# A change to a kernel

A Trainium2 kernel in raw Bass. Each change is traced through the code before it is run; then its result is given, and at the end why.

## The inputs

From the reference program:

~~~python
kernel_name = 'mk_flamingo_gated_d4_seqx_r4_675da3'
~~~

The reference program's inputs, by name, type and shape:

~~~text
x: float32 [8, 112, 512]
ctx_2048: float32 [8, 375, 512]
itok_BxS_0_1023: int32 [8, 112]
mask_BxSx4224_bf0: bool [8, 112, 1056]
g_xattn: float32 [4]
g_ffn: float32 [4]
L0_xattn_W_kvc: float32 [512, 128]
L0_xattn_W_dq: float32 [512, 192]
L0_xattn_W_uq: float32 [192, 2048]
L0_xattn_W_qr: float32 [192, 1024]
L0_xattn_W_uk: float32 [128, 2048]
L0_xattn_W_kr: float32 [128, 64]
L0_xattn_W_uv: float32 [128, 2048]
L0_xattn_W_o: float32 [2048, 512]
L0_ffn_wa: float32 [512, 16]
L0_ffn_rg: float32 [16, 512, 256]
L0_ffn_rgb: float32 [16, 256]
L0_ffn_rw1: float32 [16, 512, 256]
L0_ffn_rb1: float32 [16, 256]
L0_ffn_rw2: float32 [16, 256, 512]
L0_ffn_rb2: float32 [16, 512]
L0_ffn_sg: float32 [2, 512, 256]
L0_ffn_sgb: float32 [2, 256]
L0_ffn_sw1: float32 [2, 512, 256]
L0_ffn_sb1: float32 [2, 256]
L0_ffn_sw2: float32 [2, 256, 512]
L0_ffn_sb2: float32 [2, 512]
L1_xattn_Wq: float32 [512, 512]
L1_xattn_bq: float32 [512]
L1_xattn_Wk: float32 [512, 512]
L1_xattn_bk: float32 [512]
L1_xattn_Wv: float32 [512, 512]
L1_xattn_bv: float32 [512]
L1_xattn_Wo: float32 [512, 512]
L1_xattn_bo: float32 [512]
L1_ffn_gate_w: float32 [16, 512]
L1_ffn_w_gate: float32 [16, 512, 352]
L1_ffn_w_up: float32 [16, 512, 352]
L1_ffn_w_down: float32 [16, 352, 512]
L1_ffn_sw_gate: float32 [512, 704]
L1_ffn_sw_up: float32 [512, 704]
L1_ffn_sw_down: float32 [704, 512]
L2_xattn_decay: float32 []
L2_xattn_W_in: float32 [512, 512]
L2_xattn_b_in: float32 [512]
L2_xattn_W_out: float32 [512, 512]
L2_xattn_b_out: float32 [512]
L2_xattn_gamma: float32 [512]
L2_xattn_beta: float32 [512]
L2_ffn_gate_w: float32 [16, 512]
L2_ffn_w13: float32 [16, 704, 512]
L2_ffn_w2: float32 [16, 512, 352]
L2_ffn_sw13: float32 [1408, 512]
L2_ffn_sw2: float32 [512, 704]
L3_xattn_wq: float32 [512, 512]
L3_xattn_wk: float32 [512, 512]
L3_xattn_wv: float32 [512, 512]
L3_xattn_wo: float32 [512, 512]
L3_ffn_w1: float32 [1365, 512]
L3_ffn_w3: float32 [1365, 512]
L3_ffn_w2: float32 [512, 1365]
~~~

## The kernel

This version passes the check below. Parts that the changes do not touch are left out, as marked.

~~~python
from contextlib import ExitStack
import numpy as np
import concourse.bass as bass
from concourse import mybir
F32 = mybir.dt.float32
F32R = mybir.dt.float32r
I32 = mybir.dt.int32
U32 = mybir.dt.uint32
ALU = mybir.AluOpType
ACT = mybir.ActivationFunctionType
AX_X = mybir.AxisListType.X
B, TOK, D = 8, 112, 512
# ... lines 13 to 30 left out
BLK = 128
def most_blocks(top_k):
    return (E + (NT * top_k - top_k) // BLK + 1) // 2 * 2
# ... lines 34 to 38 left out
class Chip:
    def __init__(self, nc, ctx):
# ... lines 41 to 50 left out
        self.before = sb("before", [TOK, TOK])
# ... lines 52 to 59 left out
        self.slot_tokens = sb("slot_tokens", [BLK, MAX_BLOCKS], U32)
# ... lines 61 to 75 left out
        self.banks = ctx.enter_context(nc.psum_tensor("bank", [128, 8, 512], F32))
        self.bank = [self.banks[:, i, :] for i in range(8)]
# ... lines 78 to 207 left out
def router_stage(nc, s, name, top_k, layer, softmax, eps, shared, ring, capacity=None):
    NB = most_blocks(top_k)
    width, func, biases = shared.width, shared.func, shared.biases
    chunks = chunks_of(width)
    FC = len(chunks)
    PIECES = 2 * FC
    with ExitStack() as ctx:
        def sb(n, shape, dt=F32):
            return ctx.enter_context(nc.sbuf_tensor(f"{name}_{n}", shape, dt))
        (exp_done, step, hot_done, rank_done, rows_stored, ranks_read, split, ones_made, listed,
         tokens_ready, chosen_ids, g_done, u_done, act_done, h_done, y_done, y_added, extra, own_added, gates_ready, gT_done,
         gT_copied) = s.sems(
            name, "exp_done", "step", "hot_done", "rank_done", "rows_stored", "ranks_read",
            "split", "ones_made", "listed", "tokens_ready", "chosen_ids", "g_done", "u_done", "act_done", "h_done", "y_done",
# ... lines 222 to 224 left out
        hT = sb("hT", [128, FC, NT])
        slot_all = sb("slot_all", [TOK, top_k, B])
        slot_i = sb("slot_i", [TOK, top_k, B], U32)
        in_block = sb("in_block", [TOK, top_k, B])
        start_of = sb("start_of", [TOK, top_k, B])
        at_place = sb("at_place", [TOK, 2, B // 2, BLK], F32R)
        in_blocks = sb("in_blocks", [TOK, B // 2, NB])
        token_in = sb("token_in", [TOK, 2, B // 2, NB], F32R)
        if biases:
            bg, bu = sb("bg", [128, FC]), sb("bu", [128, FC])
# ... lines 235 to 244 left out
        top = s.weights
        top_i = sb("top_i", [TOK, B, 8], U32)
        top_f = sb("top_f", [TOK, B, 8])
        wsum = sb("wsum", [TOK, B])
        winv = sb("winv", [TOK, B])
        hot = sb("hot", [TOK, top_k, B, E])
        part = sb("part", [TOK, B, E])
        mix = sb("mix", [TOK, B, E]) if biases else None
        chosen = sb("chosen", [TOK, B, E])
        running = sb("running", [TOK, B + 1, E])
        kept = sb("kept", [TOK, B, E])
        place = sb("place", [TOK, B, E])
        kept_k = sb("kept_k", [TOK, B])
        counts = sb("counts", [TOK, E])
        over_t = sb("over_t", [TOK, E, 7])
        blocks = sb("blocks", [TOK, E])
        upto = sb("upto", [TOK, E])
        first = sb("first", [TOK, E])
        first_slot = sb("first_slot", [TOK, E])
        at = sb("at", [1, NB, E])
        expert = sb("expert", [1, NB])
        parity = sb("parity", [1, NB])
        field = sb("field", [1, NB])
        pairs = sb("pairs", [1, NB // 2])
        pair_count = sb("pair_count", [1, 1])
        logits = logits_of(s)
        ranks = s.bank[5][0:TOK, 0:B * E]
        rank = ranks.rearrange("p (b e) -> p b e", b=B)
        counted = s.bank[5][0:TOK, B * E:B * E + E]
        block = ctx.enter_context(nc.Block())
        @block.sync
        def _(sp):
            sp.dma_start(s.xn_rows.rearrange("(b p) d -> p b d", p=TOK), s.xn[:, :, :]).then_inc(rows_stored, 16)
            if biases:
                sp.dma_start(bg[:, :], biases[0][:, E, :]).then_inc(extra, 16)
                sp.dma_start(bu[:, :], biases[1][:, E, :]).then_inc(extra, 16)
                sp.dma_start(bd[:, :], biases[2]).then_inc(extra, 16)
            load_shared(sp, shared, 1)
            ring.load_first(sp)
            sp.wait_ge(rows_stored, 16)
        @block.gpsimd
        def _(pool):
            pool.wait_ge(s.cleared, 16 * CLEARS)
            pool.wait_ge(tokens_ready, 1)
            for v in range(2):
                pool.tensor_copy(ring.ids[:, v:v + 1], s.slot_tokens[:, v:v + 1]).then_inc(chosen_ids, 1)
            pool.wait_ge(rows_stored, 16)
            for v in range(2):
                pool.wait_ge(chosen_ids, v + 1)
                pool.indirect_dma_start(ring.xg[:, v, :], None, s.xn_rows,
                                        bass.IndirectOffsetOnAxis(ap=ring.ids[:, v:v + 1], axis=0))\
                    .then_inc(ring.xg_loaded[v], 16)
        @block.tensor
        def _(pe):
            def gate_up(q, between=None):
                half, (f0, fn) = q // FC, chunks[q % FC]
                if q >= 2:
                    pe.wait_ge(h_done, q - 1)
                for weight, out, done in ((wg, s.bank[2 * (q % 2)], g_done), (wu, s.bank[2 * (q % 2) + 1], u_done)):
                    if between and weight is wu:
                        between()
                    for k in range(KD):
                        mm = pe.matmul(out[0:fn, 0:HALF], weight[:, k, f0:f0 + fn],
                                       s.xnT[:, k, half * HALF:(half + 1) * HALF], start=(k == 0), stop=(k == KD - 1))
                    mm.then_inc(done, 1)
            def ranks_and_counts():
                pe.wait_ge(hot_done, 1)
                pe.matmul(counted, s.ones[0:TOK, 0:TOK], running[:, B, :], start=True, stop=True)
                pe.matmul(ranks, s.ones[0:TOK, 0:TOK], running[:, 0:B, :].rearrange("p b e -> p (b e)"),
                          start=True, stop=False)
                pe.matmul(ranks, s.before[:, :], chosen[:, :, :].rearrange("p b e -> p (b e)"),
                          start=False, stop=True).then_inc(rank_done, 1)
            pe.wait_ge(shared.loaded[0], 16 * 4)
            gate_up(0)
            gate_up(1, between=ranks_and_counts)
            gate_up(2)
            gate_up(3)
            if biases:
                pe.wait_ge(gates_ready, 1)
                for b in range(B):
# ... lines 325 to 349 stand in the diff
                    pe.matmul(out, gT[:, b * TOK:(b + 1) * TOK], bd[:, :], start=True, stop=False)
                for c, (f0, fn) in enumerate(chunks):
# ... lines 352 to 357 stand in the diff
                act.wait_ge(step, 3)
                act.activation(expd[:, :, :], shifted[:, :, :], ACT.Exp).then_inc(exp_done, 1)
            else:
                act.activation(expd[:, :, :], logits, ACT.Exp, scale=-1.0).then_inc(exp_done, 1)
            if biases:
                act.wait_ge(extra, 48)
            for q in range(PIECES):
                f0, fn = chunks[q % FC]
                act.wait_ge(g_done, q + 1)
                if q >= 2:
                    act.wait_ge(h_done, q - 1)
                kind = dict(bias=bg[0:fn, q % FC:q % FC + 1]) if biases else {}
                act.activation(acted[0:fn, q % 2, :], s.bank[2 * (q % 2)][0:fn, 0:HALF], func, **kind).then_inc(act_done, 1)
            if biases:
                act.wait_ge(gT_done, 1)
                for i in range(2):
                    act.activation(gT[:, i * HALF:(i + 1) * HALF], s.bank[6 + i][0:E + 2, 0:HALF], ACT.Copy)\
                       .then_inc(gT_copied, 1)
        @block.vector
        def _(dve):
            chain = [0]
            def then(instruction):
                chain[0] += 1
                instruction.then_inc(step, 1)
                dve.wait_ge(step, chain[0])
            def over(ap):
                return ap.unsqueeze(2).to_broadcast([TOK, B, E])
            def each_tile(ap):
                return ap.unsqueeze(1).to_broadcast([TOK, B, E])
            def hidden(q):
                half, c, (f0, fn) = q // FC, q % FC, chunks[q % FC]
                dve.wait_ge(u_done, q + 1)
                dve.wait_ge(act_done, q + 1)
                out = hT[0:fn, c, half * HALF:(half + 1) * HALF]
                up = s.bank[2 * (q % 2) + 1][0:fn, 0:HALF]
                if biases:
                    dve.scalar_tensor_tensor(out=out, in0=up, scalar=bu[0:fn, c:c + 1], in1=acted[0:fn, q % 2, :],
                                             op0=ALU.add, op1=ALU.mult).then_inc(h_done, 1)
                else:
                    dve.tensor_tensor(out, up, acted[0:fn, q % 2, :], ALU.mult).then_inc(h_done, 1)
            then(dve.memset(running[:, 0, :], 0.0))
            if softmax:
                then(dve.tensor_reduce(lmax[:, :], logits, AX_X, ALU.max))
                then(dve.tensor_tensor(shifted[:, :, :], logits, over(lmax[:, :]), ALU.subtract))
                dve.wait_ge(exp_done, 1)
                then(dve.tensor_reduce(esum[:, :], expd[:, :, :], AX_X, ALU.add))
                then(dve.reciprocal(einv[:, :], esum[:, :]))
                then(dve.tensor_tensor(scores[:, :, :], expd[:, :, :], over(einv[:, :]), ALU.mult))
            else:
                dve.wait_ge(exp_done, 1)
                then(dve.tensor_scalar(denom[:, :, :], expd[:, :, :], 1.0, None, ALU.add))
                then(dve.reciprocal(scores[:, :, :], denom[:, :, :]))
            for b in range(B):
                op = dve.max(top[:, b, :], scores[:, b, :])
            then(op)
            for b in range(B):
                op = dve.max_index(top_i[:, b, :], top[:, b, :], scores[:, b, :])
            then(op)
            then(dve.tensor_copy(top_f[:, :, :], top_i[:, :, :]))
            for k in range(top_k):
                op = dve.tensor_tensor(hot[:, k, :, :], each_tile(s.expert_ids[:, :]), over(top_f[:, :, k]), ALU.is_equal)
            then(op)
            then(dve.tensor_tensor(chosen[:, :, :], hot[:, 0, :, :], hot[:, 1, :, :], ALU.add))
            for k in range(2, top_k):
                then(dve.tensor_tensor(chosen[:, :, :], chosen[:, :, :], hot[:, k, :, :], ALU.add))
            for b in range(B):
                then(dve.tensor_tensor(running[:, b + 1, :], running[:, b, :], chosen[:, b, :], ALU.add))
            dve.sem_inc(hot_done, 1)
            then(dve.tensor_reduce(wsum[:, :], top[:, :, 0:top_k], AX_X, ALU.add))
            if eps:
                then(dve.tensor_scalar(wsum[:, :], wsum[:, :], eps, None, ALU.add))
            then(dve.reciprocal(winv[:, :], wsum[:, :]))
            then(dve.tensor_tensor(top[:, :, 0:top_k], top[:, :, 0:top_k],
                                   winv[:, :].unsqueeze(2).to_broadcast([TOK, B, top_k]), ALU.mult))
            if biases:
                dve.wait_ge(extra, 48)
            hidden(0)
            if biases:
                then(dve.tensor_tensor(mix[:, :, :], hot[:, 0, :, :], over(top[:, :, 0]), ALU.mult))
                for k in range(1, top_k):
                    then(dve.tensor_tensor(part[:, :, :], hot[:, k, :, :], over(top[:, :, k]), ALU.mult))
                    then(dve.tensor_tensor(mix[:, :, :], mix[:, :, :], part[:, :, :], ALU.add))
                dve.tensor_copy(gates[:, E:E + 2, :], s.ones[0:TOK, 0:2 * B].rearrange("p (u b) -> p u b", u=2))
                dve.tensor_copy(gates[:, 0:E, :].rearrange("p e b -> p b e"), mix[:, :, :]).then_inc(gates_ready, 1)
            then(dve.tensor_scalar(top[:, :, 0:top_k], top[:, :, 0:top_k], s.tanh_g[0:TOK, 4 + layer:5 + layer], None,
                                   ALU.mult))
            dve.wait_ge(rank_done, 1)
            if capacity:
                then(dve.tensor_scalar(kept[:, :, :], rank, float(capacity), None, ALU.is_lt))
                then(dve.tensor_scalar(counts[:, :], counted, float(capacity), None, ALU.min))
                then(dve.tensor_scalar(place[:, :, :], rank, float(capacity - 1), None, ALU.min))
            else:
                then(dve.tensor_copy(counts[:, :], counted))
                then(dve.tensor_copy(place[:, :, :], rank))
            dve.sem_inc(ranks_read, 1)
            then(dve.tensor_tensor(over_t[:, :, :], counts[:, :].unsqueeze(2).to_broadcast([TOK, E, 7]),
                                   s.thresholds[:, :].unsqueeze(1).to_broadcast([TOK, E, 7]), ALU.is_gt))
            then(dve.tensor_reduce(blocks[:, :], over_t[:, :, :], AX_X, ALU.add))
            then(dve.tensor_tensor_scan(upto[:, :], s.ones[0:TOK, 0:E], blocks[:, :], 0.0, ALU.mult, ALU.add))
            then(dve.tensor_tensor(first[:, :], upto[:, :], blocks[:, :], ALU.subtract))
            then(dve.tensor_scalar(first_slot[:, :], first[:, :], float(BLK), None, ALU.mult))
            then(dve.tensor_tensor(place[:, :, :], place[:, :, :], each_tile(first_slot[:, :]), ALU.add))
            for k in range(top_k):
                then(dve.tensor_tensor(part[:, :, :], hot[:, k, :, :], place[:, :, :], ALU.mult))
                then(dve.tensor_reduce(slot_all[:, k, :], part[:, :, :], AX_X, ALU.add))
                then(dve.tensor_copy(s.slots[:, k, :], slot_all[:, k, :]))
                if capacity:
                    then(dve.tensor_tensor(part[:, :, :], hot[:, k, :, :], kept[:, :, :], ALU.mult))
                    then(dve.tensor_reduce(kept_k[:, :], part[:, :, :], AX_X, ALU.add))
                    then(dve.tensor_tensor(top[:, :, k], top[:, :, k], kept_k[:, :], ALU.mult))
                    then(dve.tensor_scalar(kept_k[:, :], kept_k[:, :], -1.0, -float(NB * BLK), ALU.add, ALU.mult))
                    then(dve.tensor_tensor(slot_all[:, k, :], slot_all[:, k, :], kept_k[:, :], ALU.add))
                if k == 0:
                    hidden(1)
            then(dve.tensor_copy(slot_i[:, :, :], slot_all[:, :, :]))
            then(dve.tensor_scalar(slot_i[:, :, :], slot_i[:, :, :], BLK - 1, None, ALU.bitwise_and))
            then(dve.tensor_copy(in_block[:, :, :], slot_i[:, :, :]))
            then(dve.tensor_tensor(start_of[:, :, :], slot_all[:, :, :], in_block[:, :, :], ALU.subtract))
            def one_hots(i):
                k, of = i // 2, slice(i % 2 * (B // 2), (i % 2 + 1) * (B // 2))
                if i >= 2:
                    dve.wait_ge(listed, i - 1)
                dve.tensor_tensor(at_place[:, i % 2, :, :], s.places[:, :].unsqueeze(1).to_broadcast([TOK, B // 2, BLK]),
                                  in_block[:, k, of].unsqueeze(2).to_broadcast([TOK, B // 2, BLK]),
                                  ALU.is_equal).then_inc(ones_made, 1)
                if i:
                    dve.wait_ge(ones_made, 2 * i)
                dve.tensor_tensor(in_blocks[:, :, :],
                                  s.block_starts[:, 0:NB].unsqueeze(1).to_broadcast([TOK, B // 2, NB]),
                                  start_of[:, k, of].unsqueeze(2).to_broadcast([TOK, B // 2, NB]),
                                  ALU.is_equal).then_inc(split, 1)
                dve.wait_ge(split, i + 1)
                dve.tensor_tensor(token_in[:, i % 2, :, :], in_blocks[:, :, :],
                                  s.token_ids[:, of].unsqueeze(2).to_broadcast([TOK, B // 2, NB]),
                                  ALU.mult).then_inc(ones_made, 1)
            hidden(2)
# ... lines 494 to 499 stand in the diff
            then(dve.tensor_tensor(at[:, :, :], at[:, :, :],
                                   s.turns[0:1, :].unsqueeze(1).to_broadcast([1, NB, E]), ALU.mult))
            then(dve.tensor_reduce(parity[:, :], at[:, :, :], AX_X, ALU.add))
            then(dve.tensor_copy(s.table[0:1, 0:NB], parity[:, :]))
            then(dve.tensor_tensor(field[:, :], expert[:, :], parity[:, :], ALU.subtract))
            then(dve.tensor_scalar(field[:, :], field[:, :], 1.0, load_inc(layer) / 2, ALU.add, ALU.mult))
            then(dve.tensor_scalar(s.table[0:1, MAX_BLOCKS:MAX_BLOCKS + NB], field[:, :], 1.0, None, ALU.add))
            then(dve.tensor_tensor(field[:, :], expert[:, :], parity[:, :], ALU.add))
            then(dve.tensor_scalar(field[:, :], field[:, :], -1.0, load_inc(layer) / 2, ALU.add, ALU.mult))
            then(dve.tensor_scalar(s.table[0:1, 2 * MAX_BLOCKS:2 * MAX_BLOCKS + NB], field[:, :], 1.0, None, ALU.add))
            then(dve.memset(s.table[0:1, 3 * MAX_BLOCKS:3 * MAX_BLOCKS + 2], 0))
            then(dve.tensor_copy(s.table[0:1, 3 * MAX_BLOCKS + 2:3 * MAX_BLOCKS + E], first[0:1, 1:E - 1]))
            then(dve.tensor_tensor(pairs[:, :], upto[0:1, E - 1:E].to_broadcast([1, NB // 2]), s.twos[0:1, 0:NB // 2],
                                   ALU.is_gt))
            then(dve.tensor_reduce(pair_count[:, :], pairs[:, :], AX_X, ALU.add))
# ... lines 515 to 521 stand in the diff
                    dve.scalar_tensor_tensor(out=s.x[:, b, :], in0=s.xn[:, b, :],
# ... lines 523 to 534 stand in the diff
    return 16 * (3 if layer == 0 else 2)
class Ring:
    def __init__(self, nc, ctx, s, name, dram, width, biases):
        def sb(n, shape, dt=F32):
            return ctx.enter_context(nc.sbuf_tensor(f"{name}_{n}", shape, dt))
        self.dram, self.width, self.biases = dram, width, biases
        self.wg = sb("wg", [128, 2, KD, width])
        self.wu = sb("wu", [128, 2, KD, width])
        self.wd = sb("wd", [128, 2, len(chunks_of(width)), D])
        self.bias_rows = sb("bias_rows", [BLK, 2, 2, width]) if biases is not None else None
        self.ids = sb("ids", [BLK, 2], U32)
        self.xg = sb("xg", [BLK, 2, D])
        self.xg_loaded = s.sems(name, "xg_loaded0", "xg_loaded1")
        self.w_loaded = s.sems(name, "w_loaded0", "w_loaded1")
        self.d_loaded = s.sems(name, "d_loaded0", "d_loaded1")
    def load_gate_up(self, sp, e, v):
        load_gate_up(sp, self.dram, e, self.wg[:, v, :, :], self.wu[:, v, :, :], self.w_loaded[v])
    def load_biases(self, sp, e, v):
        rows = self.biases[bass.ds(e, 1)].rearrange("o i f -> o (i f)").to_broadcast([BLK, 2 * self.width])
        sp.dma_start(self.bias_rows[:, v, :, :].rearrange("p i f -> p (i f)"), rows).then_inc(self.w_loaded[v], 16)
    def load_down(self, sp, e, v):
        load_down(sp, self.dram, e, self.width, self.wd[:, v, :, :], self.d_loaded[v])
        if self.biases is not None:
            sp.sem_inc(self.d_loaded[v], 16)
    def load_first(self, sp):
        for v in range(2):
            sp.sem_inc(self.w_loaded[v], 1)
            sp.sem_inc(self.d_loaded[v], 1)
            self.load_gate_up(sp, v, v)
            if self.biases is not None:
                self.load_biases(sp, v, v)
            self.load_down(sp, v, v)
class Shared:
    def __init__(self, nc, ctx, s, name, w_gate, w_up, w_down, width, func, biases=None):
        self.name, self.dram, self.width, self.func, self.biases = name, (w_gate, w_up, w_down), width, func, biases
        FC = len(chunks_of(width))
        self.w = [[ctx.enter_context(nc.sbuf_tensor(f"{name}_shared_{n}{i}", shape, F32))
                   for n, shape in (("g", [128, KD, width]), ("u", [128, KD, width]), ("d", [128, FC, D]))] for i in range(2)]
        self.loaded = s.sems(name, "shared0", "shared1")
        self.stored = s.sems(name, "stored0", "stored1")
def chunks_of(width):
    return [(c * 128, min(128, width - c * 128)) for c in range((width + 127) // 128)]
def load_unit(eng, dram, u, width, wg, wu, wd, done):
    load_gate_up(eng, dram, u, wg, wu, done)
    load_down(eng, dram, u, width, wd, done)
def load_gate_up(eng, dram, u, wg, wu, done):
    one = bass.ds(u, 1)
    eng.dma_start(wg[:, :, :], dram[0][one].rearrange("o (k p) f -> p (o k) f", p=128)).then_inc(done, 16)
    eng.dma_start(wu[:, :, :], dram[1][one].rearrange("o (k p) f -> p (o k) f", p=128)).then_inc(done, 16)
def load_down(eng, dram, u, width, wd, done):
    first = width // 128 * 128 if width % 128 else width - 128
    one = bass.ds(u, 1)
    eng.dma_start(wd[:, 0:first // 128, :],
                  dram[2][one, 0:first].rearrange("o (c p) f -> p (o c) f", p=128)).then_inc(done, 16)
    eng.dma_start(wd[0:width - first, first // 128, :],
                  dram[2][one, first:width].rearrange("o p f -> (o p) f")).then_inc(done, 16)
def load_shared(eng, shared, i):
    load_unit(eng, shared.dram, E + i, shared.width, *shared.w[i], shared.loaded[i])
def pairs_less_one(eng, s, top_k):
    at = 3 * MAX_BLOCKS + E
    return eng.value_load(s.table[0:1, at:at + 1], min_val=1, max_val=most_blocks(top_k) // 2 - 1)
def combine_stage(nc, s, name, shared, layer, top_k):
    width, func, biases = shared.width, shared.func, shared.biases
    chunks = chunks_of(width)
    FC = len(chunks)
    PIECES = 2 * FC
    DEPTH = 4
    with ExitStack() as ctx:
        def sb(n, shape, dt=F32):
            return ctx.enter_context(nc.sbuf_tensor(f"{name}_{n}", shape, dt))
        g_done, u_done, act_done, h_done, y_done, y_added, extra, combined, outputs_stored = s.sems(
            name, "g_done", "u_done", "act_done", "h_done", "y_done", "y_added", "extra", "combined", "outputs_stored")
        spare = sb("spare", [128, 1])
        gathered = s.sems(name, *[f"gathered{j}" for j in range(DEPTH)])
        wg, wu, wd = shared.w[1]
        acted = sb("acted", [128, 2, HALF])
        hT = sb("hT", [128, FC, NT])
        if biases:
            bg, bu = sb("bg", [128, FC]), sb("bu", [128, FC])
        rows = sb("rows", [TOK, DEPTH, D])
# ... lines 615 to 621 left out
        def _(pool):
            pool.wait_ge(outputs_stored, 1)
            for j in range(top_k * B):
# ... lines 625 to 631 left out
        def _(pe):
            pe.wait_ge(shared.loaded[1], 16 * 4)
            for q in range(PIECES):
                half, (f0, fn) = q // FC, chunks[q % FC]
                if q >= 2:
                    pe.wait_ge(h_done, q - 1)
# ... lines 638 to 642 left out
            for b in range(B):
                pe.wait_ge(h_done, FC * (1 + b // (B // 2)))
                if b >= 4:
                    pe.wait_ge(y_added, b - 3)
                for c, (f0, fn) in enumerate(chunks):
                    mm = pe.matmul(s.bank[4 + b % 4][0:TOK, :], hT[0:fn, c, b * TOK:(b + 1) * TOK], wd[0:fn, c, :],
                                   start=(c == 0), stop=(c == FC - 1))
                mm.then_inc(y_done, 1)
        @block.scalar
        def _(act):
            pairs = pairs_less_one(act, s, top_k)
# ... lines 654 to 658 left out
            for q in range(PIECES):
                f0, fn = chunks[q % FC]
                act.wait_ge(g_done, q + 1)
                if q >= 2:
                    act.wait_ge(h_done, q - 1)
                kind = dict(bias=bg[0:fn, q % FC:q % FC + 1]) if biases else {}
                act.activation(acted[0:fn, q % 2, :], s.bank[2 * (q % 2)][0:fn, 0:HALF], func, **kind).then_inc(act_done, 1)
        @block.vector
        def _(dve):
            added = [0]
            def combine_some(upto, own=0):
                if own:
                    dve.wait_ge(y_added, own)
                for j in range(added[0], min(upto, top_k * B)):
# ... lines 673 to 682 left out
            for q in range(PIECES):
                half, c, (f0, fn) = q // FC, q % FC, chunks[q % FC]
# ... lines 685 to 688 left out
                if biases:
                    dve.scalar_tensor_tensor(out=out, in0=up, scalar=bu[0:fn, c:c + 1], in1=acted[0:fn, q % 2, :],
                                             op0=ALU.add, op1=ALU.mult).then_inc(h_done, 1)
                else:
                    dve.tensor_tensor(out, up, acted[0:fn, q % 2, :], ALU.mult).then_inc(h_done, 1)
                combine_some(5 * (q + 1))
            rest = top_k * B - added[0]
            for b in range(B):
# ... lines 697 to 701 left out
                combine_some(top_k * B - rest + (b + 1) * rest // B, own=b + 1)
def routed_blocks_stage(nc, s, name, layer, top_k, ring, shared, width, func):
    chunks = chunks_of(width)
    FC = len(chunks)
    with ExitStack() as ctx:
        def sb(n, shape, dt=F32):
            return ctx.enter_context(nc.sbuf_tensor(f"{name}_{n}", shape, dt))
        (ids_copied, tx_done, xT_copied, g_done, u_done, act_done,
         h_done, th_done, hT_copied, y_done, y_copied) = s.sems(
            name, "ids_copied", "tx_done", "xT_copied", "g_done",
            "u_done", "act_done", "h_done", "th_done", "hT_copied", "y_done", "y_copied")
# ... lines 713 to 722 left out
        hT = sb("hT", [128, 2, FC, BLK])
# ... lines 724 to 726 left out
        def over_blocks(eng, first, step, last):
            pairs = pairs_less_one(eng, s, top_k)
# ... lines 729 to 734 left out
        def _(sp):
            with sp.Fori(1, E // 2) as i:
                for v in range(2):
# ... lines 738 to 741 left out
                    if bias_rows is not None:
                        sp.wait_ge(h_done, free_at + 2)
# ... lines 744 to 747 left out
        def _(pool):
            pairs = pairs_less_one(pool, s, top_k)
            pool.memset(spare[:, :], 0.0)
            with pool.Fori(1, pairs + 1) as i:
                for v in range(2):
                    n = i * 2 + v
                    pool.wait_ge(tx_done, n + 1)
                    pool.tensor_copy(ids[:, v:v + 1], s.slot_tokens[:, bass.ds(n, 1)]).then_inc(ids_copied, 1)
# ... lines 756 to 760 left out
        def _(pe):
# ... lines 762 to 775 left out
            def gate_up(n, v, m, entry):
# ... lines 777 to 780 left out
                pe.wait_ge(h_done, n + 1)
# ... lines 782 to 787 left out
            def turn_h(n, v, m):
                pe.wait_ge(h_done, n + 3)
# ... lines 790 to 793 left out
            def down(n, v, m, entry):
# ... lines 795 to 799 left out
                for c, (f0, fn) in enumerate(chunks):
                    mm = pe.matmul(bank_y[v][:, :], hT[0:fn, v, c, :],
                                   wd[0:fn, bass.ds(at, 1), c, :].rearrange("p o f -> p (o f)"),
                                   start=(c == 0), stop=(c == FC - 1))
# ... lines 804 to 823 left out
        def _(act):
# ... lines 825 to 832 left out
            def hidden(n, v, m):
                act.wait_ge(g_done if bias_rows is None else g_biased, n + 1)
                act.wait_ge(h_done, n + 1)
# ... lines 836 to 854 left out
        def _(dve):
            dve.sem_inc(h_done, 2)
# ... lines 857 to 865 left out
            def product(n, v, m):
# ... lines 867 to 875 left out
                dve.tensor_tensor(h[:, v, :], up, acted[:, v, :], ALU.mult).then_inc(h_done, 1)
# ... lines 877 to 901 left out
def routed_ffn(nc, s, d, layer, top_k, width, func, softmax, eps, capacity=None):
# ... lines 903 to 905 left out
    with ExitStack() as own:
        shared = Shared(nc, own, s, f"f{layer}", *dram, width, func, biases)
        with ExitStack() as of_ring:
# ... lines 909 to 915 left out
            router_stage(nc, s, f"r{layer}", top_k, layer, softmax, eps, shared, ring, capacity)
            routed_blocks_stage(nc, s, f"f{layer}b", layer, top_k, ring, shared, width, func)
        combine_stage(nc, s, f"f{layer}c", shared, layer, top_k)
# ... lines 919 to 1840 left out
def ternary_ffn_stage(nc, s, d, t):
# ... lines 1842 to 1845 left out
    PIECES = 2 * L3_CHUNKS
    with ExitStack() as ctx:
        def sb(n, shape, dt=F32):
            return ctx.enter_context(nc.sbuf_tensor(f"f3_{n}", shape, dt))
        below_done, tern_done, xhi_done, xlo_done, g_done, u_done, act_done, h_done, hi_done, lo_done, y_done, y_added = s.sems(
            "f3", "below_done", "tern_done", "xhi_done", "xlo_done", "g_done", "u_done", "act_done", "h_done", "hi_done",
# ... lines 1852 to 1877 left out
        def _(pe):
            def piece(n):
                c, half = n // 2, n % 2
                pe.wait_ge(tern_done, 3 * c + 2)
                if n >= 2:
                    pe.wait_ge(h_done, n - 1)
# ... lines 1884 to 1907 left out
            for n in range(PIECES):
# ... lines 1909 to 1913 left out
        def _(act):
            for half in range(2):
                act.activation(xr[:, 0, :, halves(half)], s.xnT[:, :, halves(half)], ACT.Copy).then_inc(xhi_done, 1)
            for n in range(PIECES + 1):
                if n < PIECES:
                    act.wait_ge(g_done, n + 1)
                    if n >= 2:
                        act.wait_ge(h_done, n - 1)
                    act.activation(acted[:, n % 2, :], s.bank[2 * (n % 2)][:, 0:HALF], ACT.Silu,
                                   scale=t.scale[:, 0:1]).then_inc(act_done, 1)
                if n >= 1:
                    c, half = (n - 1) // 2, (n - 1) % 2
                    u = unit_of[c]
                    act.wait_ge(h_done, n)
# ... lines 1928 to 1932 left out
        def _(dve):
# ... lines 1934 to 1946 left out
            def hidden(n):
# ... lines 1948 to 1952 left out
                dve.scalar_tensor_tensor(out=h[:, n % 2, :], in0=s.bank[2 * (n % 2) + 1][:, 0:HALF],
                                         scalar=t.scale[:, 1:2], in1=acted[:, n % 2, :],
                                         op0=ALU.mult, op1=ALU.mult).then_inc(h_done, 1)
# ... lines 1956 to 1973 left out
            for n in range(PIECES):
# ... lines 1975 to 1981 left out
            rest_of_hidden(PIECES - 1)
# ... lines 1983 to 2157 left out
~~~

## The check

Each version is built for the chip and then run in the instruction-level simulator with its race detector on. The run must end, and the outputs must be finite and agree with the reference within bounds. A version can fail by a data race, a semaphore race, a deadlock, NaN or inf, wrong values, a read of memory that it has not written, or a refusal by the build. The simulator fills memory that was never written with NaN and refuses most reads of bytes that still belong to an earlier tile.

## Change 1, to the kernel above

~~~diff
--- before.py
+++ after.py
@@ -325,25 +325,25 @@
                     mm = pe.transpose(s.bank[6 + b // 4][0:E + 2, (b % 4) * TOK:(b % 4 + 1) * TOK], gates[:, :, b],
                                       s.ident[0:TOK, 0:TOK])
                 mm.then_inc(gT_done, 1)
+            listing = [0]
+            def list_slots():
+                for i in range(listing[0], min(listing[0] + 2, 2 * top_k)):
+                    pe.wait_ge(ones_made, 2 * (i + 1))
+                    for b in range(B // 2):
+                        mm = pe.matmul(s.bank[4][:, 0:NB], at_place[:, i % 2, b, :], token_in[:, i % 2, b, :],
+                                       start=(i == 0 and b == 0), stop=(i == 2 * top_k - 1 and b == B // 2 - 1))
+                    mm.then_inc(listed, 1)
+                    listing[0] += 1
+            list_slots()
             for q in range(4, PIECES):
                 gate_up(q)
-            pe.wait_ge(ranks_read, 1)
+                list_slots()
             if biases:
                 pe.wait_ge(extra, 48)
                 pe.wait_ge(gT_copied, 2)
-            def list_slots():
-                pe.wait_ge(h_done, PIECES)
-                for i in range(2 * top_k):
-                    pe.wait_ge(ones_made, 2 * (i + 1))
-                    for b in range(B // 2):
-                        mm = pe.matmul(s.bank[0][:, 0:NB], at_place[:, i % 2, b, :], token_in[:, i % 2, b, :],
-                                       start=(i == 0 and b == 0), stop=(i == 2 * top_k - 1 and b == B // 2 - 1))
-                    mm.then_inc(listed, 1)
             for b in range(B):
-                if b == B // 4:
-                    list_slots()
-                out = s.bank[4 + b % 4][0:TOK, :]
-                pe.wait_ge(h_done, FC * (1 + b // (B // 2)))
+                out = s.bank[b % 4][0:TOK, :]
+                pe.wait_ge(h_done, PIECES - 1 if b < 2 else PIECES)
                 if b >= 4:
                     pe.wait_ge(y_added, b - 3)
                 if biases:
@@ -352,6 +352,7 @@
                     mm = pe.matmul(out, hT[0:fn, c, b * TOK:(b + 1) * TOK], wd[0:fn, c, :],
                                    start=(c == 0 and not biases), stop=(c == FC - 1))
                 mm.then_inc(y_done, 1)
+                list_slots()
         @block.scalar
         def _(act):
             if softmax:
@@ -494,6 +495,9 @@
             one_hots(0)
             one_hots(1)
             hidden(3)
+            if PIECES > 4:
+                one_hots(2)
+                one_hots(3)
             ids = s.block_ids[0:1, 0:NB].unsqueeze(2).to_broadcast([1, NB, E])
             then(dve.tensor_tensor(at[:, :, :], ids, first[0:1, :].unsqueeze(1).to_broadcast([1, NB, E]), ALU.is_ge))
             then(dve.tensor_reduce(expert[:, :], at[:, :, :], AX_X, ALU.add))
@@ -515,7 +519,9 @@
             then(dve.tensor_scalar(s.table[0:1, 3 * MAX_BLOCKS + E:], pair_count[:, :], -1.0, None, ALU.add))
             for q in range(4, PIECES):
                 hidden(q)
-            for i in range(2, 2 * top_k):
+                one_hots(2 * q - 4)
+                one_hots(2 * q - 3)
+            for i in range(2 * PIECES - 4 if PIECES > 4 else 2, 2 * top_k):
                 one_hots(i)
             if biases:
                 for b in range(B):
@@ -523,12 +529,11 @@
                                              scalar=s.tanh_g[0:TOK, 4 + layer:5 + layer], in1=s.x[:, b, :],
                                              op0=ALU.mult, op1=ALU.add).then_inc(own_added, 1)
                 dve.wait_ge(own_added, B)
+            dve.wait_ge(listed, 2 * top_k)
+            dve.tensor_copy(s.slot_tokens[:, 0:NB], s.bank[4][:, 0:NB]).then_inc(tokens_ready, 1)
             for b in range(B):
-                if b == B // 4:
-                    dve.wait_ge(listed, 2 * top_k)
-                    dve.tensor_copy(s.slot_tokens[:, 0:NB], s.bank[0][:, 0:NB]).then_inc(tokens_ready, 1)
                 dve.wait_ge(y_done, b + 1)
-                dve.scalar_tensor_tensor(out=s.x[:, b, :], in0=s.bank[4 + b % 4][0:TOK, :],
+                dve.scalar_tensor_tensor(out=s.x[:, b, :], in0=s.bank[b % 4][0:TOK, :],
                                          scalar=s.tanh_g[0:TOK, 4 + layer:5 + layer], in1=s.x[:, b, :],
                                          op0=ALU.mult, op1=ALU.add).then_inc(y_added, 1)
 def load_inc(layer):
~~~

### Trace

**Step 1. Hunks in order.**
- Hunk 1 (PE): `list_slots` becomes incremental, two values of `i` per call. It writes bank 4 instead of bank 0, and is called before piece 4, after each later piece and (hunk 2) after each shared-output tile. `pe.wait_ge(ranks_read, 1)` and the `h_done` wait inside `list_slots` go. Shared outputs move from banks 4..7 to banks 0..3, with a new `h_done` wait.
- Hunk 3 (DVE): `one_hots(2)` and `(3)` follow `hidden(3)` when `PIECES > 4`.
- Hunk 4: two `one_hots` follow each `hidden(q)` for q ≥ 4, and the remaining range starts later.
- Hunk 5: the `slot_tokens` copy reads bank 4 and precedes all `y_done` waits. The output adds read banks 0..3.

**Step 2. Who else uses bank 4?** Pieces use banks 0..3, `ranks` and `counted` use bank 5, and the gate transposes use banks 6 and 7. `logits_of(s)` is left out, so its bank is not visible. Could the listing overwrite logits still being read? The first listing waits for `ones_made` ≥ 4. DVE reaches that after `dve.wait_ge(exp_done, 1)`, which covers ACT's read, and after its own softmax reads, each closed by `then`. Whichever bank the logits use, they are dead by then.

**Step 3. The accumulation group in bank 4.** `start` is set at i=0, b=0 and `stop` at i=2*top_k-1, b=3. Pieces and outputs run in between, but their starts clear bits only in banks 0..3. The Trainium skill's PSUM page says that a first matmul clears its own 2 KiB bank over the quadrants it writes. The partial sum in bank 4 therefore survives. Its 128 output partitions and NB columns match the copy.

**Step 4. Removed waits.** `ranks_read` protected bank 5 from output tile b=1. No output now goes there, and no later matmul of this stage writes it. The old `h_done` wait in `list_slots` protected bank 0, which the listing no longer touches. The transposed gates in banks 6 and 7 are no longer overwritten either.

**Step 5. Output tiles against pieces.** The last even piece, PIECES-2, uses banks 0 and 1; the last odd piece uses banks 2 and 3. For b=0,1 PE waits for `h_done` ≥ PIECES-1, so `hidden(PIECES-2)` has read bank 1. That `hidden` waited for `act_done` ≥ PIECES-1, so ACT has read bank 0. The hT columns for b=0,1 are in half 0 and need FC pieces, and PIECES-1 = 2FC-1 ≥ FC. For b=2 and above the wait is PIECES, covering banks 2 and 3 and half 1. At b=4, bank 0 is rewritten after `y_added` ≥ 1; b=7 waits for ≥ 4, and bank 3 was read by add 3. No bank conflict appears.

**Step 6. Run with PIECES = 4, top_k = 4.** DVE does `one_hots(0)`, `one_hots(1)`, with `ones_made` reaching 4. PE lists i=0,1 and `listed` becomes 2. DVE does `hidden(3)`, the table work, then `one_hots(2)` (needs `listed` ≥ 1) and `(3)` (needs 2). PE waits for `h_done` ≥ 3, does tile 0 and lists 2,3 at `ones_made` 8. After tile 1 it lists 4,5, and after tile 2 it lists 6,7. `listed` = 8 lets the token copy run, then y add 0, which frees PE at b=4. This ends.

**Step 7. Run with PIECES = 6, top_k = 4.** PE lists 0,1, then `gate_up(4)` waits for `h_done` ≥ 3, given by `hidden(2)`. DVE goes through `hidden(3)`, `one_hots(2)`, `(3)`; PE lists 2,3 after piece 4. DVE does `hidden(4)`, then `one_hots(4)` (needs `listed` 3) and `(5)` (needs 4), both available. PE does piece 5 on `h_done` ≥ 4 and lists 4,5. DVE does `hidden(5)`, then `one_hots(6)` (needs 5) and `(7)` (needs 6). PE does tile 0 at `h_done` ≥ 5 and lists 6,7. The remaining range starts at 8 and is empty. All eight have been made exactly once.

**Step 8. Do the counts hold for other shapes?** Two limits follow.
- The DVE loop has no `min`: its last index is 2*(PIECES-1)-3 = 2*PIECES-5. With PIECES > 4 this needs top_k ≥ PIECES-2. PIECES=6 with top_k=2 would index `in_block[:, 2, ...]` beyond its dimension.
- DVE now waits for all of `listed` before any y add, while PE at b=4 waits for `y_added` ≥ 1. By then PE has made 1 + (PIECES-4) + 4 calls, listing 2*(PIECES+1) values. This needs top_k ≤ PIECES+1. PIECES=4 with top_k=6 would hang at 10 of 12.

The widths and `top_k` values passed to `routed_ffn` are left out. The printed code needs top_k from 2 (`hot[:, 1]`) to 8 (`top_f` width), which does not settle either limit. This stays open and is the main doubt.

**Step 9. Double buffers and semaphore counts.** `one_hots(i)` reuses slot i%2 after `listed` ≥ i-1, so listing i-2 has completed. `in_blocks` is reused after `ones_made` ≥ 2i. The increment order remains at_place(i), token_in(i), at_place(i+1) on the single DVE queue. PE's `2*(i+1)` names token_in(i). The inserted `hidden` and `then` calls use other semaphores. `in_block`, `start_of` and `token_ids` are not rewritten in the moved region, since the table work writes `at`, `expert`, `parity`, `field`, `pairs`, `pair_count` and `s.table`.

**Step 10. Biased path.** PE's first `list_slots` comes after the transposes. DVE produced `gates_ready` before `one_hots`, so there is no inversion. ACT copies gT after its last piece, which needs `g_done` ≥ PIECES. PE has issued every piece before it waits for `gT_copied`. The last ACT piece needs `h_done` ≥ PIECES-2, which DVE reaches before the last listing dependence of its piece loop: `one_hots(2q-3)` at q=PIECES-1 needs `listed` = 2*PIECES-6, given after PE's piece PIECES-2. For PIECES=4 the remaining `one_hots(2)` and `(3)` need `listed` ≥ 1 and 2, which PE gives before tile 0; tile 0 needs gT, which ACT makes independently of those. The `own_added` section reads x and waits for B before the adds.

**Step 11. Token copy.** `dve.wait_ge(listed, 2 * top_k)` orders PE's writes of bank 4 before the DVE read. Pool waits for `tokens_ready`. Operands are PSUM to SBUF uint32 on DVE, which is legal, and PE no longer writes bank 4.

**Step 12. Weighing.** The riskiest new accesses are tiles 0 and 1 in banks 0 and 1 while the last piece is in banks 2 and 3; `pe.wait_ge(h_done, PIECES - 1 if b < 2 else PIECES)` closes them. Ordering, banks and accumulation hold. The remaining danger is an unseen (width, top_k) pair outside the window of Step 8, a hang or an index fault. The formula guarded by `PIECES > 4` and moderate top_k values fit that window, so the forecast is a pass with that reserve.

Verdict before the run: it passes the check (chance of passing: 73 in 100).

### Result

The version passed the check. It also gave the right result on a Trainium2 chip.

## Why change 1 passed

A near version deadlocked:

~~~text
DeadlockException: Deadlock detected!
simulate(): machine quiescent with 51 timeline(s) still parked — deadlock:
  core 0 I-2204: parked on SemWait { wait: SyncWait { sync_type: semaphore, id: 173, ant_name: Some("r0_tokens_ready"), wait_mode: sem_ge_imm, wait_value: Some(1), wait_reg: None }, receive_overhead_ns: 35 }
  core 0 I-2282: parked on SemWait { wait: SyncWait { sync_type: semaphore, id: 171, ant_name: Some("r0_ones_made"), wait_mode: sem_ge_imm, wait_value: Some(6), wait_reg: None }, receive_overhead_ns: 29 }
[cut]
~~~

From that version to this one:

~~~diff
--- before.py
+++ after.py
@@ -522,5 +522,5 @@
                 one_hots(2 * q - 4)
                 one_hots(2 * q - 3)
-            for i in range(2 * PIECES - 4, 2 * top_k):
+            for i in range(2 * PIECES - 4 if PIECES > 4 else 2, 2 * top_k):
                 one_hots(i)
             if biases:
~~~

The easiest place to break is the hand-over of indices between the two DVE loops. In the case `PIECES` = 4, `if PIECES > 4:` skips `one_hots(2)` and `one_hots(3)` and `range(4, PIECES)` is empty. The last loop must then start at 2, which `range(2 * PIECES - 4 if PIECES > 4 else 2, 2 * top_k)` ensures. With more pieces, the first loops end at 2 * PIECES - 5, so the formula continues without a gap.

The near version started at 2 * PIECES - 4 = 4 even with four pieces, so indices 2 and 3 were never made. `ones_made` stayed at 4. PE, in the `list_slots()` after tile 0, waits for 2 * (2 + 1) = 6: the message shows a wait on `r0_ones_made` for 6. DVE would likely be held by `dve.wait_ge(listed, 2 * top_k)`, needing 4 while `listed` is 2; the printed part of the message does not show that wait. The token copy is never reached, so `r0_tokens_ready` stays below 1, the other wait shown.

Banks hold too: from its first matmul on the listing keeps bank 4 to itself, and `PIECES - 1 if b < 2 else PIECES` frees banks 0..3 of the pieces before the output tiles. These rules come from the code; the message confirms the first.

The trace in hindsight. The forecast was right. Step 6 decided it, by making every index at four pieces; Step 7 did so at six.

Step 2 is false in "The first listing waits for `ones_made` ≥ 4": i=0 waits for 2, and 4 belongs to i=1. DVE has still passed its softmax by then.

Step 10 is false in "given after PE's piece PIECES-2": `listed` is 2(q-2) after piece q, so 2 * PIECES - 6 comes after piece PIECES-1. At six pieces that is 6, after piece 5. No cycle results.

Step 1's "the remaining range starts later" fails at four pieces, where it still starts at 2.

Step 8's limits rested on left-out widths and `top_k` values; the pass settles that the shapes used break neither. Other shapes are not run.

To carry over. When a loop's early iterations are moved behind a guard, list the indices made on both sides of the guard and compare them with the consumer's waits, including the shape where the guard is false.
